# A change to a kernel

A Trainium2 kernel in raw Bass. Each change is traced through the code before it is run; then its result is given, and at the end why.

## The inputs

From the reference program:

~~~python
kernel_name = 'mk_flamingo_gated_d1_seqx_r8_b1fdb4'
~~~

The reference program's inputs, by name, type and shape:

~~~text
x: float32 [4, 512, 128]
ctx_1024: float32 [4, 77, 128]
g_xattn: float32 [1]
g_ffn: float32 [1]
L0_xattn_W_q: float32 [128, 128]
L0_xattn_b_q: float32 [128]
L0_xattn_W_k: float32 [128, 128]
L0_xattn_b_k: float32 [128]
L0_xattn_W_v: float32 [128, 128]
L0_xattn_b_v: float32 [128]
L0_ffn_gate_w: float32 [8, 128]
L0_ffn_gate_up_proj: float32 [8, 1024, 128]
L0_ffn_down_proj: float32 [8, 128, 512]
~~~

## The kernel

This version passes the check below. Parts that the changes do not touch are left out, as marked.

~~~python
from contextlib import ExitStack
import concourse.bass as bass
from concourse import mybir
P = 128
ALU = mybir.AluOpType
ACT = mybir.ActivationFunctionType
AX_X = mybir.AxisListType.X
F32 = mybir.dt.float32
F32R = mybir.dt.float32r
F16 = mybir.dt.float16
I32 = mybir.dt.int32
B, S, D = 4, 512, 128
KEYS = 77
E, FF = 8, 512
TOKENS = B * S
NT = TOKENS // P
IPB = NT // B
TOPK = 2
NS = TOKENS * TOPK // P + E - 1
NSP = NS + 5
ROWS = TOKENS + P
ROW = D + E
FC = FF // P
SCALE = float(D) ** -0.5
EPS = 1e-5
RING = 4
RAW = 3
C_ID, C_TRI, C_ONE, C_IOTA, C_REV, C_IE, C_TOK, C_PIDX = 0, 128, 256, 384, 512, 520, 528, 544
C_W = 545
W_K, W_Q, W_V, W_G, W_BK, W_BQ = 0, 128, 256, 384, 392, 393
W_W = 394
def flamingo_block(nc, x, ctxT, attn_w, b_v, gates, gate_up, down, consts, out):
    ctx = ExitStack()
    with ctx:
        def sb(name, shape, dt=F32):
            return ctx.enter_context(nc.sbuf_tensor(name, shape, dt))
        def sem(name):
            return ctx.enter_context(nc.semaphore(name))
        table = nc.dram_tensor("token_table", [ROWS, ROW], F32, kind="Internal").ap()
        cst = sb("cst", [P, C_W])
        aw = sb("aw", [P, W_W])
        cxT = sb("cxT", [P, B * KEYS])
        bv = sb("bv", [1, D])
        gts = sb("gts", [P, 2])
        tg = sb("tg", [P, 2])
        xin = sb("xin", [P, NT, D])
        gu_raw = sb("gu_raw", [P, RAW, 2 * FF])
        gu_hi = sb("gu_hi", [P, E * 2 * FF], F32R)
# ... lines 49 to 51 left out
        dn_v = dn[:, :].rearrange("p (e c h d) -> p e c h d", e=E, c=FC, h=2)
        ident = cst[:, C_ID:C_ID + P]
        kT = sb("kT", [P, B * KEYS])
        kkT = sb("kkT", [P, B * KEYS])
        crow = sb("crow", [1, B * KEYS])
        vv = sb("vv", [KEYS, B * D])
        st = sb("st", [P, NT, 6])
        ln = sb("ln", [P, 8, NT])
        lni = sb("lni", [P, 2, NT], I32)
        xn = sb("xn", [P, 2, IPB, D])
        xnT = sb("xnT", [P, 2, IPB * P])
        pr = sb("pr", [P, 2, IPB, KEYS])
        prT = sb("prT", [KEYS, 2, IPB * P])
        mx = sb("mx", [P, NT])
# ... lines 66 to 68 left out
        x1 = sb("x1", [P, NT, D])
        tab = sb("tab", [P, NT, ROW])
        hT = sb("hT", [P, 2, IPB * P])
        zpad = sb("zpad", [P, ROW])
        lg = sb("lg", [P, NT, E])
        lg2 = sb("lg2", [P, NT, E])
        eq = sb("eq", [P, NT, E])
        top = sb("top", [P, 2, NT])
        key = sb("key", [P, 2, NT])
        oh = sb("oh", [P, TOPK, NT, E])
        gap = sb("gap", [P, NT])
        ex = sb("ex", [P, NT])
        wt = sb("wt", [P, TOPK, NT])
        den = sb("den", [P, NT])
        cew = sb("cew", [P, TOPK, NT, E])
# ... lines 84 to 92 left out
        pos_i = sb("pos_i", [P, 3, TOPK * NT], I32)
        posq = sb("posq", [P, TOPK * NT])
        poss = sb("poss", [P, TOPK * NT])
        ohq = sb("ohq", [P, TOPK * NT, P], F16)
        ohs = xin[:, :, :].rearrange("p j d -> p (j d)")[:, 0:TOPK * NT * NS].rearrange(
            "p (n s) -> p n s", s=NS)
        oht = sb("oht", [P, TOPK * NT, NS], F16)
# ... lines 100 to 112 left out
        sg = xn[:, :, :, :].rearrange("p q i d -> p q (i d)")
# ... lines 114 to 116 left out
        ys = sb("ys", [P, RING, D])
        ps = [ctx.enter_context(nc.psum_tensor(f"ps{i}", [P, 512], F32)) for i in range(8)]
        s_cst = sem("s_cst")
        s_aw = sem("s_aw")
        s_xin = [sem(f"s_xin{b}") for b in range(B)]
        s_raw = [sem(f"s_raw{e}") for e in range(E)]
        s_whi = [sem(f"s_whi{e}") for e in range(E)]
        s_wlo = sem("s_wlo")
        s_tg = sem("s_tg")
        s_kp = sem("s_kp")
        s_ks = sem("s_ks")
        s_dve = sem("s_dve")
        s_st = sem("s_st")
        s_xn = sem("s_xn")
        s_xnTp = sem("s_xnTp")
        s_xnT = sem("s_xnT")
        s_sc = sem("s_sc")
        s_nm = sem("s_nm")
        s_pr = sem("s_pr")
        s_prTp = sem("s_prTp")
        s_prT = sem("s_prT")
        s_pv = sem("s_pv")
        s_x1 = sem("s_x1")
        s_h = sem("s_h")
        s_hTp = sem("s_hTp")
        s_hT = sem("s_hT")
# ... lines 143 to 145 left out
        s_ce = sem("s_ce")
# ... lines 147 to 149 left out
        s_ohs = sem("s_ohs")
        s_oht = sem("s_oht")
        s_ohq = sem("s_ohq")
# ... lines 153 to 181 left out
        def in_steps(eng, step):
            for t in range(-2, FULL0):
                step(t, t % RING)
            with eng.Fori(FULL0, FULL1, RING) as i:
                for u in range(RING):
                    step(i + u, (FULL0 + u) % RING)
            for t in range(FULL1, NS + 3):
                step(t, t % RING)
        def tile_is(t, ahead):
            return not isinstance(t, int) or 0 <= t + ahead < NS
        def gathered(t, r):
            return (t - r) * 4 + 16
        @block.sync
        def _(sp):
            for b in range(B):
                sp.dma_start(xin[:, b * IPB:(b + 1) * IPB, :], x_v[b]).then_inc(s_xin[b], 16)
            for e in range(E):
                if e >= RAW:
                    sp.wait_ge(s_wlo, 2 * (e - RAW + 1))
                sp.dma_start(gu_raw[:, e % RAW, :],
                             gate_up[:, e * 2 * FF:(e + 1) * 2 * FF]).then_inc(s_raw[e], 16)
                sp.dma_start(dn_raw[:, e % RAW, :],
                             down[:, e * FF:(e + 1) * FF]).then_inc(s_raw[e], 16)
            sp.wait_ge(s_zp, 1)
            sp.dma_start(table[TOKENS:ROWS, :], zpad[:, :]).then_inc(s_tab, 16)
            sp.dma_start(out[TOKENS:ROWS, :], zpad[:, 0:D]).then_inc(s_out, 16)
            for b in range(B):
                sp.wait_ge(s_x1, b + 1)
                sp.dma_start(out_v[b], x1[:, b * IPB:(b + 1) * IPB, :]).then_inc(s_out, 16)
            sp.wait_ge(s_ce, 1)
            for b in range(B):
                sp.dma_start(table_v[b], tab[:, b * IPB:(b + 1) * IPB, :]).then_inc(s_tab, 16)
            sp.wait_ge(s_out, 16 * (B + 1))
            sp.wait_ge(s_sca, 16 * NS)
        @block.gpsimd
        def _(pool):
            nc.gpsimd.memset(zpad[:, :], 0.0).then_inc(s_zp, 1)
            for e in range(E):
                g0, g1, d0, d1 = e * 2 * FF, (e + 1) * 2 * FF, e * FF, (e + 1) * FF
                pool.dma_start(gu_hi[:, g0:g1], gate_up[:, g0:g1]).then_inc(s_whi[e], 16)
                pool.dma_start(dn_v[:, e, :, 0, :],
                               down[:, d0:d1].rearrange("p (c d) -> p c d", c=FC)).then_inc(s_whi[e], 16)
            for e in range(E):
                g0, g1 = e * 2 * FF, (e + 1) * 2 * FF
                pool.wait_ge(s_raw[e], 32)
                pool.wait_ge(s_whi[e], 32)
                nc.gpsimd.tensor_tensor(gu_lo[:, g0:g1], gu_raw[:, e % RAW, :],
                                        gu_hi[:, g0:g1].bitcast(F32), ALU.subtract).then_inc(s_wlo, 1)
                nc.gpsimd.tensor_tensor(dn_v[:, e, :, 1, :],
                                        dn_raw[:, e % RAW, :].rearrange("p (c d) -> p c d", c=FC),
                                        dn_v[:, e, :, 0, :].bitcast(F32), ALU.subtract).then_inc(s_wlo, 1)
            pool.wait_ge(s_ohs, 1)
            tok = cst[:, C_TOK:C_TOK + NT].unsqueeze(1).unsqueeze(3)
            for k in range(TOPK):
                a, z = k * NT, (k + 1) * NT
                nc.gpsimd.tensor_tensor(oht[:, a:z, :], ohs[:, a:z, :],
                                        cst[:, C_TOK:C_TOK + NT].unsqueeze(2).broadcast_to([P, NT, NS]),
                                        ALU.mult).then_inc(s_oht, 1)
            LAG = 6
            def index_for_gather(t, r):
                if not isinstance(t, int) or t >= RING:
                    pool.wait_ge(s_g[r], gathered(t - RING, r))
                    nc.gpsimd.tensor_copy(gidx[:, r:r + 1], idx[:, bass.ds(t, 1)]).then_inc(s_gi, 1)
                else:
                    nc.gpsimd.tensor_copy(gidx[:, r:r + 1], idx[:, t:t + 1]).then_inc(s_gi0, 1)
            def index_for_scatter(t, r):
                nc.gpsimd.tensor_copy(sidx[:, r:r + 1], idx[:, bass.ds(t, 1)]).then_inc(s_si, 1)
            def gather(t, r):
                if not isinstance(t, int) or t >= RING:
# ... lines 251 to 261 left out
            def scatter(t, r):
                pool.wait_ge(s_y, t + 1)
                if not isinstance(t, int) or t > 0:
                    pool.wait_ge(s_sca, t * 16)
                if not isinstance(t, int) or t + 1 < NS:
                    index_for_scatter(t + 1, (r + 1) % RING)
                pool.wait_ge(s_out, 16 * (B + 1))
                pool.wait_ge(s_si, t + 1)
                pool.indirect_dma_start(out[:, :], bass.IndirectOffsetOnAxis(sidx[:, r:r + 1], 0),
                                        ys[:, r, :], None, compute_op=ALU.add).then_inc(s_sca, 16)
# ... lines 272 to 289 left out
        def _(act_e):
            act_e.dma_start(cst[:, :], consts).then_inc(s_cst, 16)
            act_e.dma_start(aw[:, :], attn_w).then_inc(s_aw, 16)
            act_e.dma_start(cxT[:, :], ctxT).then_inc(s_aw, 16)
            act_e.dma_start(bv[:, :], b_v).then_inc(s_aw, 16)
            act_e.dma_start(gts[:, :], gates.partition_broadcast(P)).then_inc(s_aw, 16)
            act_e.wait_ge(s_aw, 64)
            nc.scalar.activation(tg[:, :], gts[:, :], ACT.Tanh).then_inc(s_tg, 1)
            act_e.wait_ge(s_kp, 1)
            nc.scalar.activation(kT[:, :], ps[0][:, 0:B * KEYS], ACT.Identity,
                                 bias=aw[:, W_BK:W_BK + 1]).then_inc(s_ks, 1)
            act_e.wait_ge(s_kp, 2)
            nc.scalar.copy(kkT[:, :], ps[1][:, 0:B * KEYS]).then_inc(s_ks, 1)
            nc.scalar.copy(crow[:, :], ps[2][0:1, 0:B * KEYS]).then_inc(s_ks, 1)
            nc.scalar.copy(vv[:, :], ps[3][0:KEYS, :]).then_inc(s_ks, 1)
            def probs(b):
                act_e.wait_ge(s_nm, b + 1)
                if b >= 2:
                    act_e.wait_ge(s_prTp, b - 1)
                for i in range(IPB):
                    j = b * IPB + i
                    last = nc.scalar.activation(pr[:, b % 2, i, :], ps[2 + b % 2][:, i * KEYS:(i + 1) * KEYS],
                                                ACT.Exp, bias=nmx[:, j:j + 1], scale=SCALE,
                                                accum_out=sm[:, j:j + 1])
                last.then_inc(s_pr, 1)
            def xn_out(b):
                act_e.wait_ge(s_xnTp, b + 1)
                if b >= 2:
                    act_e.wait_ge(s_sc, b - 1)
                nc.scalar.copy(xnT[:, b % 2, :], ps[b % 2][:, :]).then_inc(s_xnT, 1)
            def prT_out(b):
                act_e.wait_ge(s_prTp, b + 1)
                if b >= 2:
                    act_e.wait_ge(s_pv, b - 1)
                nc.scalar.copy(prT[:, b % 2, :], ps[4 + b % 2][0:KEYS, :]).then_inc(s_prT, 1)
            for b in range(B + 1):
                if b < B:
                    xn_out(b)
                if b >= 1:
                    prT_out(b - 1)
                if b < B:
                    probs(b)
            for b in range(B):
                act_e.wait_ge(s_hTp, b + 1)
                if b >= 2:
                    act_e.wait_ge(s_lg, b - 1)
                nc.scalar.copy(hT[:, b % 2, :], ps[b % 2][:, :]).then_inc(s_hT, 1)
            act_e.wait_ge(s_gap, 1)
            nc.scalar.activation(ex[:, :], gap[:, :], ACT.Exp).then_inc(s_ex, 1)
            nc.scalar.preload_act_table(ACT.Silu)
            def step(t, r):
                q = r % 2
                if tile_is(t, 0):
                    act_e.wait_ge(s_up, t + 1)
                    nc.scalar.activation(sg[:, q, :], ps[2 * q][:, :], ACT.Silu).then_inc(s_silu, 1)
                if tile_is(t, -1):
                    act_e.wait_ge(s_aT, t)
                    nc.scalar.copy(ahi[:, 1 - q, :], ps[5 - q][:, :]).then_inc(s_ahi, 1)
                if tile_is(t, -2):
                    rr = (r - 2) % RING
# ... lines 350 to 354 left out
                if tile_is(t, 2):
                    act_e.wait_ge(s_xT, t + 3)
                    nc.scalar.copy(xhi[:, q, :], ps[7][:, q * P:(q + 1) * P]).then_inc(s_xhi, 1)
            in_steps(act_e, step)
        @block.vector
        def _(dve):
            done = [0]
            def link(ins):
                done[0] += 1
                ins.then_inc(s_dve, 1)
                dve.wait_ge(s_dve, done[0])
            V = nc.vector
            def rstd(tiles, m_out, r_out):
                n = tiles.stop - tiles.start
                me, qe, mo, qo = (st[:, tiles, c] for c in (1, 2, 4, 5))
                dif, qq, d2, y, t1, t2 = (ln[:, c, 0:n] for c in range(2, 8))
                V.tensor_tensor(t1, me, mo, ALU.add)
                V.tensor_tensor(dif, me, mo, ALU.subtract)
                link(V.tensor_tensor(qq, qe, qo, ALU.add))
                V.tensor_scalar(m_out, t1, 0.5, None, ALU.mult)
                link(V.scalar_tensor_tensor(d2, dif, 0.25, dif, ALU.mult, ALU.mult))
                link(V.scalar_tensor_tensor(t2, qq, 1.0 / D, d2, ALU.mult, ALU.add))
                var = d2
                link(V.tensor_scalar(var, t2, EPS, None, ALU.add))
                link(V.tensor_scalar(lni[:, 0, 0:n], var.bitcast(I32), 1, None, ALU.arith_shift_right))
                link(V.tensor_scalar(lni[:, 1, 0:n], lni[:, 0, 0:n], -1.0, float(0x5F3759DF),
                                     ALU.mult, ALU.add))
                y0 = lni[:, 1, 0:n].bitcast(F32)
                for k in range(3):
                    link(V.tensor_tensor(t1, y0, y0, ALU.mult))
                    link(V.scalar_tensor_tensor(t2, t1, -0.5, var, ALU.mult, ALU.mult))
                    dst = r_out if k == 2 else y
                    link(V.scalar_tensor_tensor(dst, t2, 1.5, y0, ALU.add, ALU.mult))
                    y0 = y
# ... lines 389 to 392 left out
            for b in range(B):
                dve.wait_ge(s_xin[b], 16)
                for i in range(IPB):
                    j = b * IPB + i
                    last = V.bn_stats(st[:, j, :], xin[:, j, :])
            link(last)
            rstd(slice(0, NT), ln[:, 0, :], ln[:, 1, :])
            def norm(b):
                if b >= 2:
                    dve.wait_ge(s_xnTp, b - 1)
                for i in range(IPB):
                    j = b * IPB + i
                    last = V.tensor_scalar(xn[:, b % 2, i, :], xin[:, j, :], ln[:, 0, j:j + 1],
                                           ln[:, 1, j:j + 1], ALU.subtract, ALU.mult)
                last.then_inc(s_xn, 1)
            def negmax(b):
                a, z = b * IPB, (b + 1) * IPB
                dve.wait_ge(s_sc, b + 1)
                link(V.tensor_reduce(mx[:, a:z], ps[2 + b % 2][:, 0:IPB * KEYS]
                                     .rearrange("p (i k) -> p i k", k=KEYS), AX_X, ALU.max))
                V.tensor_scalar(nmx[:, a:z], mx[:, a:z], -SCALE, None, ALU.mult).then_inc(s_nm, 1)
            def residual(b):
                a, z = b * IPB, (b + 1) * IPB
                dve.wait_ge(s_pr, b + 1)
                link(V.reciprocal(sm[:, a:z], sm[:, a:z]))
                link(V.tensor_scalar(rsm[:, a:z], sm[:, a:z], tg[:, 0:1], None, ALU.mult))
                dve.wait_ge(s_pv, b + 1)
                for i in range(IPB):
                    j = a + i
                    last = V.scalar_tensor_tensor(x1[:, j, :], ps[6 + b % 2][:, i * D:(i + 1) * D],
                                                  rsm[:, j:j + 1], xin[:, j, :], ALU.mult, ALU.add)
                last.then_inc(s_x1, 1)
                dve.wait_ge(s_x1, b + 1)
                for i in range(IPB):
                    last = V.bn_stats(st[:, a + i, :], x1[:, a + i, :])
                link(last)
            dve.wait_ge(s_tg, 1)
            norm(0)
            norm(1)
            for b in range(B):
                negmax(b)
                if b + 2 < B:
                    norm(b + 2)
                if b >= 1:
                    residual(b - 1)
            residual(B - 1)
            rstd(slice(0, NT), ln[:, 0, :], ln[:, 1, :])
            for b in range(B):
                for i in range(IPB):
                    j = b * IPB + i
                    last = V.tensor_scalar(tab[:, j, 0:D], x1[:, j, :], ln[:, 0, j:j + 1],
                                           ln[:, 1, j:j + 1], ALU.subtract, ALU.mult)
                last.then_inc(s_h, 1)
            def over_e(a):
                return a.unsqueeze(2).broadcast_to([P, NT, E])
            rev = cst[:, C_REV:C_REV + E].unsqueeze(1).broadcast_to([P, NT, E])
            dve.wait_ge(s_lg, B)
            link(V.tensor_copy(lg[:, :, :], ps[2][:, 0:NT * E].rearrange("p (j e) -> p j e", e=E)))
            src = lg
            for k in range(TOPK):
                link(V.tensor_reduce(top[:, k, :], src[:, :, :], AX_X, ALU.max))
                link(V.tensor_tensor(eq[:, :, :], src[:, :, :], over_e(top[:, k, :]), ALU.is_equal))
# ... lines 455 to 457 left out
                if k == 0:
                    link(V.scalar_tensor_tensor(lg2[:, :, :], oh[:, 0, :, :], -3.0e38, lg[:, :, :],
                                                ALU.mult, ALU.add))
                    src = lg2
            V.tensor_tensor(gap[:, :], top[:, 1, :], top[:, 0, :], ALU.subtract).then_inc(s_gap, 1)
            link(V.tensor_tensor(sel[:, :, :], oh[:, 0, :, :], oh[:, 1, :, :], ALU.add))
            H = 64
            cur = sel[:, :, :].rearrange("p j e -> p (j e)")
            W = NT * E
            link(V.tensor_copy(pf[:, 0, H:H + W], cur))
            for n, sh in enumerate((8, 16, 32, 64)):
                a, z = n % 2, 1 - n % 2
                ins = V.tensor_tensor(pf[:, z, H:H + W], pf[:, a, H:H + W], pf[:, a, H - sh:H + W - sh], ALU.add)
                if sh == 64:
                    ins.then_inc(s_cnt, 1)
                else:
                    link(ins)
            dve.wait_ge(s_ex, 1)
            link(V.tensor_scalar(den[:, :], ex[:, :], 1.0, None, ALU.add))
            link(V.reciprocal(den[:, :], den[:, :]))
            link(V.tensor_scalar(wt[:, 0, :], den[:, :], tg[:, 1:2], None, ALU.mult))
            link(V.tensor_tensor(wt[:, 1, :], wt[:, 0, :], ex[:, :], ALU.mult))
            V.tensor_tensor(cew[:, 0, :, :], oh[:, 0, :, :], over_e(wt[:, 0, :]), ALU.mult)
            link(V.tensor_tensor(cew[:, 1, :, :], oh[:, 1, :, :], over_e(wt[:, 1, :]), ALU.mult))
            V.tensor_tensor(tab[:, :, D:ROW], cew[:, 0, :, :], cew[:, 1, :, :], ALU.add).then_inc(s_ce, 1)
            dve.wait_ge(s_np, 1)
            below, total = ps[3][:, 0:E], ps[3][:, E:2 * E]
            link(V.tensor_scalar(cnt_i[:, 0, :], total, float(P - 1), None, ALU.add))
# ... lines 486 to 505 left out
            V.tensor_copy(posq[:, :], pos_i[:, 1, :])
            link(V.tensor_copy(poss[:, :], pos_i[:, 2, :]))
            KJ = TOPK * NT
            V.tensor_tensor(ohs[:, :, :], cst[:, C_IOTA:C_IOTA + NS].unsqueeze(1).broadcast_to([P, KJ, NS]),
                            poss[:, :].unsqueeze(2).broadcast_to([P, KJ, NS]), ALU.is_equal).then_inc(s_ohs, 1)
            for k in range(TOPK):
                a, z = k * NT, (k + 1) * NT
                V.tensor_tensor(ohq[:, a:z, :], cst[:, C_IOTA:C_IOTA + P].unsqueeze(1).broadcast_to([P, NT, P]),
                                posq[:, a:z].unsqueeze(2).broadcast_to([P, NT, P]),
                                ALU.is_equal).then_inc(s_ohq, 1)
            dve.wait_ge(s_idp, 1)
            link(V.tensor_scalar(padi[:, 0:NS], ps[4][:, 0:NS], 0.0, cst[:, C_PIDX:C_PIDX + 1],
                                 ALU.is_equal, ALU.mult))
            V.scalar_tensor_tensor(idx[:, 0:NS], ps[4][:, 0:NS], float(TOKENS), padi[:, 0:NS],
                                   ALU.add, ALU.add).then_inc(s_idx, 1)
            link(V.tensor_tensor(tcmp[:, :, :],
                                 cst[:, C_IOTA:C_IOTA + NSP].unsqueeze(2).broadcast_to([P, NSP, E]),
# ... lines 523 to 530 left out
            def step(t, r):
# ... lines 532 to 544 left out
                if tile_is(t, 2):
# ... lines 546 to 550 left out
                    V.tensor_tensor(wp[:, rr, :], gx[:, rr, D:ROW],
                                    ohe[:, bass.ds(t + 2, 1), :].rearrange("p a e -> p (a e)"),
                                    ALU.mult).then_inc(s_wp, 1)
                    dve.wait_ge(s_wp, t + 3)
                    if not isinstance(t, int) or t - 2 >= 0:
                        dve.wait_ge(s_y, t - 1)
                    V.tensor_reduce(wsel[:, rr:rr + 1], wp[:, rr, :], AX_X, ALU.add).then_inc(s_ws, 1)
            in_steps(dve, step)
        @block.tensor
        def _(pe):
            T = nc.tensor
            pe.wait_ge(s_aw, 64)
            pe.wait_ge(s_cst, 16)
            T.matmul(ps[0][:, 0:B * KEYS], aw[:, W_K:W_K + D], cxT[:, :], start=True, stop=True).then_inc(s_kp, 1)
            pe.wait_ge(s_ks, 1)
            T.matmul(ps[1][:, 0:B * KEYS], aw[:, W_Q:W_Q + D], kT[:, :], start=True, stop=True)
            T.matmul(ps[2][0:1, 0:B * KEYS], aw[:, W_BQ:W_BQ + 1], kT[:, :], start=True, stop=True)
            for b in range(B):
                o = ps[3][0:KEYS, b * D:(b + 1) * D]
                T.matmul(o, cxT[:, b * KEYS:(b + 1) * KEYS], aw[:, W_V:W_V + D], start=True, stop=False)
                last = T.matmul(o, cst[0:1, C_ONE:C_ONE + KEYS], bv[0:1, :], start=False, stop=True)
            last.then_inc(s_kp, 1)
            def flip(b, src, bank, done, n=P):
                for i in range(IPB):
                    last = T.transpose(ps[bank][0:n, i * P:(i + 1) * P], src[:, b % 2, i, :], ident)
                last.then_inc(done, 1)
            def scores(b):
                pe.wait_ge(s_xnT, b + 1)
                if b >= 2:
                    pe.wait_ge(s_pr, b - 1)
                for i in range(IPB):
                    o = ps[2 + b % 2][:, i * KEYS:(i + 1) * KEYS]
                    T.matmul(o, cst[0:1, C_ONE:C_ONE + P], crow[0:1, b * KEYS:(b + 1) * KEYS],
                             start=True, stop=False)
                    last = T.matmul(o, xnT[:, b % 2, i * P:(i + 1) * P], kkT[:, b * KEYS:(b + 1) * KEYS],
                                    start=False, stop=True)
                last.then_inc(s_sc, 1)
            def context(b):
                pe.wait_ge(s_prT, b + 1)
                if b >= 2:
                    pe.wait_ge(s_x1, b - 1)
                for i in range(IPB):
                    last = T.matmul(ps[6 + b % 2][:, i * D:(i + 1) * D], prT[:, b % 2, i * P:(i + 1) * P],
                                    vv[:, b * D:(b + 1) * D], start=True, stop=True)
                last.then_inc(s_pv, 1)
            pe.wait_ge(s_ks, 4)
            for b in range(B + 1):
                if b < B:
                    pe.wait_ge(s_xn, b + 1)
                    if b >= 2:
                        pe.wait_ge(s_xnT, b - 1)
                    flip(b, xn, b % 2, s_xnTp)
                    scores(b)
                if b >= 1:
                    pe.wait_ge(s_pr, b)
                    if b >= 3:
                        pe.wait_ge(s_prT, b - 2)
                    flip(b - 1, pr, 4 + (b - 1) % 2, s_prTp, KEYS)
                    context(b - 1)
            for b in range(B):
                pe.wait_ge(s_h, b + 1)
                if b >= 2:
                    pe.wait_ge(s_hT, b - 1)
# ... lines 614 to 616 left out
                pe.wait_ge(s_hT, b + 1)
# ... lines 618 to 622 left out
            pe.wait_ge(s_cnt, 1)
            per_part = pf[:, 0, 64 + (NT - 1) * E:64 + NT * E]
            T.matmul(ps[3][:, 0:E], cst[:, C_TRI:C_TRI + P], per_part, start=True, stop=True)
            T.matmul(ps[3][:, E:2 * E], cst[:, C_ONE:C_ONE + P], per_part, start=True, stop=True).then_inc(s_np, 1)
            KJ = TOPK * NT
            for n in range(KJ):
                if n % NT == 0:
                    pe.wait_ge(s_ohq, n // NT + 1)
                    pe.wait_ge(s_oht, n // NT + 1)
                last = T.matmul(ps[4][:, 0:NS], ohq[:, n, :], oht[:, n, :], start=(n == 0), stop=(n == KJ - 1))
# ... lines 633 to 680 left out
_INS = ["x", "ctxT", "attn_w", "b_v", "gates", "gate_up", "down", "consts"]
def kernel(**inputs):
# ... lines 683 to 688 left out
    consts = _np.zeros((P, C_W), f32)
# ... lines 690 to 715 left out
    for name in _INS:
        v = arrays[f"in_{name}_dram"]
        args.append(nc.dram_tensor(f"in_{name}_dram", v.shape, _mybir.dt.from_np(v.dtype), kind="ExternalInput").ap())
    args.append(nc.dram_tensor("out_0_dram", (ROWS, D), _mybir.dt.from_np(_np.dtype("float32")),
# ... lines 720 to 724 left out
~~~

## The check

Each version is built for the chip and then run in the instruction-level simulator with its race detector on. The run must end, and the outputs must be finite and agree with the reference within bounds. A version can fail by a data race, a semaphore race, a deadlock, NaN or inf, wrong values, a read of memory that it has not written, or a refusal by the build. The simulator fills memory that was never written with NaN and refuses most reads of bytes that still belong to an earlier tile.

## Change 1, to the kernel above

~~~diff
--- before.py
+++ after.py
@@ -25,6 +25,8 @@
 EPS = 1e-5
 RING = 4
 RAW = 3
+WARM = 10
+EPD = 2
 C_ID, C_TRI, C_ONE, C_IOTA, C_REV, C_IE, C_TOK, C_PIDX = 0, 128, 256, 384, 512, 520, 528, 544
 C_W = 545
 W_K, W_Q, W_V, W_G, W_BK, W_BQ = 0, 128, 256, 384, 392, 393
@@ -51,6 +53,7 @@
         dn = sb("dn", [P, E * FC * 2 * P], F32R)
         dn_v = dn[:, :].rearrange("p (e c h d) -> p e c h d", e=E, c=FC, h=2)
         ident = cst[:, C_ID:C_ID + P]
+        warm = sb("warm", [P, FF], F16)
         kT = sb("kT", [P, B * KEYS])
         kkT = sb("kkT", [P, B * KEYS])
         crow = sb("crow", [1, B * KEYS])
@@ -58,10 +61,10 @@
         st = sb("st", [P, NT, 6])
         ln = sb("ln", [P, 8, NT])
         lni = sb("lni", [P, 2, NT], I32)
-        xn = sb("xn", [P, 2, IPB, D])
         xnT = sb("xnT", [P, 2, IPB * P])
         pr = sb("pr", [P, 2, IPB, KEYS])
         prT = sb("prT", [KEYS, 2, IPB * P])
+        mean2 = sb("mean2", [P, NT])
         mx = sb("mx", [P, NT])
         nmx = sb("nmx", [P, NT])
         sm = sb("sm", [P, NT])
@@ -70,7 +73,6 @@
         tab = sb("tab", [P, NT, ROW])
         hT = sb("hT", [P, 2, IPB * P])
         zpad = sb("zpad", [P, ROW])
-        lg = sb("lg", [P, NT, E])
         lg2 = sb("lg2", [P, NT, E])
         eq = sb("eq", [P, NT, E])
         top = sb("top", [P, 2, NT])
@@ -91,12 +93,13 @@
         pos3 = sb("pos3", [P, TOPK, NT, E])
         pos = sb("pos", [P, TOPK * NT])
         pos_i = sb("pos_i", [P, 3, TOPK * NT], I32)
-        posq = sb("posq", [P, TOPK * NT])
-        poss = sb("poss", [P, TOPK * NT])
-        ohq = sb("ohq", [P, TOPK * NT, P], F16)
-        ohs = xin[:, :, :].rearrange("p j d -> p (j d)")[:, 0:TOPK * NT * NS].rearrange(
-            "p (n s) -> p n s", s=NS)
-        oht = sb("oht", [P, TOPK * NT, NS], F16)
+        posq = sb("posq", [P, TOPK, NT], F16)
+        poss = sb("poss", [P, TOPK, NT], F16)
+        iota16 = sb("iota16", [P, P, NT], F16)
+        tok16 = sb("tok16", [P, NT], F16)
+        ohq = sb("ohq", [P, TOPK, P, NT], F16)
+        ohs = sb("ohs", [P, TOPK, NS, NT], F16)
+        oht = sb("oht", [P, TOPK, NS, NT], F16)
         padi = sb("padi", [P, NSP])
         idx = sb("idx", [P, NSP], I32)
         tcmp = sb("tcmp", [P, NSP, E])
@@ -110,23 +113,30 @@
         wsel = sb("wsel", [P, RING])
         xhi = sb("xhi", [P, 2, P], F32R)
         xlo = sb("xlo", [P, 2, P], F32R)
-        sg = xn[:, :, :, :].rearrange("p q i d -> p q (i d)")
+        sg = xin[:, :, :].rearrange("p j d -> p (j d)")[:, 0:2 * FF].rearrange("p (q f) -> p q f", q=2)
         act = xnT
         ahi = sb("ahi", [P, 2, FF], F32R)
         alo = sb("alo", [P, 2, FF], F32R)
-        ys = sb("ys", [P, RING, D])
+        ys = xin[:, NT // 2:NT // 2 + RING, :]
         ps = [ctx.enter_context(nc.psum_tensor(f"ps{i}", [P, 512], F32)) for i in range(8)]
         s_cst = sem("s_cst")
         s_aw = sem("s_aw")
         s_xin = [sem(f"s_xin{b}") for b in range(B)]
         s_raw = [sem(f"s_raw{e}") for e in range(E)]
-        s_whi = [sem(f"s_whi{e}") for e in range(E)]
+        s_whi = [sem(f"s_whi{n}") for n in range(E // EPD)]
         s_wlo = sem("s_wlo")
+        s_tgd = sem("s_tgd")
         s_tg = sem("s_tg")
         s_kp = sem("s_kp")
         s_ks = sem("s_ks")
         s_dve = sem("s_dve")
         s_st = sem("s_st")
+        s_ln1 = sem("s_ln1")
+        s_ln2 = sem("s_ln2")
+        s_warm = sem("s_warm")
+        s_io = sem("s_io")
+        s_den = sem("s_den")
+        s_wt = sem("s_wt")
         s_xn = sem("s_xn")
         s_xnTp = sem("s_xnTp")
         s_xnT = sem("s_xnT")
@@ -195,6 +205,8 @@
         def _(sp):
             for b in range(B):
                 sp.dma_start(xin[:, b * IPB:(b + 1) * IPB, :], x_v[b]).then_inc(s_xin[b], 16)
+            sp.wait_ge(s_cst, 16)
+            sp.wait_ge(s_xin[B - 1], 16)
             for e in range(E):
                 if e >= RAW:
                     sp.wait_ge(s_wlo, 2 * (e - RAW + 1))
@@ -209,35 +221,48 @@
                 sp.wait_ge(s_x1, b + 1)
                 sp.dma_start(out_v[b], x1[:, b * IPB:(b + 1) * IPB, :]).then_inc(s_out, 16)
             sp.wait_ge(s_ce, 1)
+            sp.wait_ge(s_h, B)
             for b in range(B):
                 sp.dma_start(table_v[b], tab[:, b * IPB:(b + 1) * IPB, :]).then_inc(s_tab, 16)
             sp.wait_ge(s_out, 16 * (B + 1))
             sp.wait_ge(s_sca, 16 * NS)
         @block.gpsimd
         def _(pool):
+            nc.gpsimd.memset(warm[:, :], 0.0).then_inc(s_warm, 1)
             nc.gpsimd.memset(zpad[:, :], 0.0).then_inc(s_zp, 1)
-            for e in range(E):
-                g0, g1, d0, d1 = e * 2 * FF, (e + 1) * 2 * FF, e * FF, (e + 1) * FF
-                pool.dma_start(gu_hi[:, g0:g1], gate_up[:, g0:g1]).then_inc(s_whi[e], 16)
-                pool.dma_start(dn_v[:, e, :, 0, :],
-                               down[:, d0:d1].rearrange("p (c d) -> p c d", c=FC)).then_inc(s_whi[e], 16)
+            pool.wait_ge(s_ln1, 1)
+            for j in range(NT):
+                ins = nc.gpsimd.tensor_scalar(tab[:, j, 0:D], xin[:, j, :], ln[:, 0, j:j + 1],
+                                              ln[:, 1, j:j + 1], ALU.subtract, ALU.mult)
+                if j % IPB == IPB - 1:
+                    ins.then_inc(s_xn, 1)
+            for n in range(E // EPD):
+                g0, g1 = n * EPD * 2 * FF, (n + 1) * EPD * 2 * FF
+                d0, d1 = n * EPD * FF, (n + 1) * EPD * FF
+                pool.dma_start(gu_hi[:, g0:g1], gate_up[:, g0:g1]).then_inc(s_whi[n], 16)
+                pool.dma_start(dn_v[:, n * EPD:(n + 1) * EPD, :, 0, :].rearrange("p e c d -> p (e c) d"),
+                               down[:, d0:d1].rearrange("p (c d) -> p c d", d=P)).then_inc(s_whi[n], 16)
             for e in range(E):
                 g0, g1 = e * 2 * FF, (e + 1) * 2 * FF
                 pool.wait_ge(s_raw[e], 32)
-                pool.wait_ge(s_whi[e], 32)
+                pool.wait_ge(s_whi[e // EPD], 32)
                 nc.gpsimd.tensor_tensor(gu_lo[:, g0:g1], gu_raw[:, e % RAW, :],
                                         gu_hi[:, g0:g1].bitcast(F32), ALU.subtract).then_inc(s_wlo, 1)
                 nc.gpsimd.tensor_tensor(dn_v[:, e, :, 1, :],
                                         dn_raw[:, e % RAW, :].rearrange("p (c d) -> p c d", c=FC),
                                         dn_v[:, e, :, 0, :].bitcast(F32), ALU.subtract).then_inc(s_wlo, 1)
-            pool.wait_ge(s_ohs, 1)
-            tok = cst[:, C_TOK:C_TOK + NT].unsqueeze(1).unsqueeze(3)
+            pool.wait_ge(s_den, 1)
+            nc.gpsimd.tensor_scalar(wt[:, 0, :], den[:, :], tg[:, 1:2], None, ALU.mult).then_inc(s_wt, 1)
+            pool.wait_ge(s_wt, 1)
+            nc.gpsimd.tensor_tensor(wt[:, 1, :], wt[:, 0, :], ex[:, :], ALU.mult).then_inc(s_wt, 1)
             for k in range(TOPK):
-                a, z = k * NT, (k + 1) * NT
-                nc.gpsimd.tensor_tensor(oht[:, a:z, :], ohs[:, a:z, :],
-                                        cst[:, C_TOK:C_TOK + NT].unsqueeze(2).broadcast_to([P, NT, NS]),
-                                        ALU.mult).then_inc(s_oht, 1)
-            LAG = 6
+                pool.wait_ge(s_wt, k + 1)
+                nc.gpsimd.tensor_tensor(cew[:, k, :, :], oh[:, k, :, :],
+                                        wt[:, k, :].unsqueeze(2).broadcast_to([P, NT, E]),
+                                        ALU.mult).then_inc(s_wt, 1)
+            pool.wait_ge(s_wt, 4)
+            nc.gpsimd.tensor_tensor(tab[:, :, D:ROW], cew[:, 0, :, :], cew[:, 1, :, :], ALU.add).then_inc(s_ce, 1)
+            LAG = 5
             def index_for_gather(t, r):
                 if not isinstance(t, int) or t >= RING:
                     pool.wait_ge(s_g[r], gathered(t - RING, r))
@@ -288,52 +313,67 @@
                 scatter(t - LAG, (t - LAG) % RING)
         @block.scalar
         def _(act_e):
-            act_e.dma_start(cst[:, :], consts).then_inc(s_cst, 16)
             act_e.dma_start(aw[:, :], attn_w).then_inc(s_aw, 16)
             act_e.dma_start(cxT[:, :], ctxT).then_inc(s_aw, 16)
             act_e.dma_start(bv[:, :], b_v).then_inc(s_aw, 16)
-            act_e.dma_start(gts[:, :], gates.partition_broadcast(P)).then_inc(s_aw, 16)
-            act_e.wait_ge(s_aw, 64)
-            nc.scalar.activation(tg[:, :], gts[:, :], ACT.Tanh).then_inc(s_tg, 1)
+            act_e.dma_start(cst[:, :], consts).then_inc(s_cst, 16)
+            act_e.dma_start(gts[:, :], gates.partition_broadcast(P)).then_inc(s_tgd, 16)
             act_e.wait_ge(s_kp, 1)
             nc.scalar.activation(kT[:, :], ps[0][:, 0:B * KEYS], ACT.Identity,
                                  bias=aw[:, W_BK:W_BK + 1]).then_inc(s_ks, 1)
             act_e.wait_ge(s_kp, 2)
             nc.scalar.copy(kkT[:, :], ps[1][:, 0:B * KEYS]).then_inc(s_ks, 1)
             nc.scalar.copy(crow[:, :], ps[2][0:1, 0:B * KEYS]).then_inc(s_ks, 1)
+            act_e.wait_ge(s_kp, 3)
             nc.scalar.copy(vv[:, :], ps[3][0:KEYS, :]).then_inc(s_ks, 1)
+            act_e.wait_ge(s_tgd, 16)
+            nc.scalar.activation(tg[:, :], gts[:, :], ACT.Tanh).then_inc(s_tg, 1)
+            def xn_out(b):
+                act_e.wait_ge(s_xnTp, b + 1)
+                nc.scalar.copy(xnT[:, b % 2, :], ps[b % 2][:, :]).then_inc(s_xnT, 1)
             def probs(b):
                 act_e.wait_ge(s_nm, b + 1)
-                if b >= 2:
-                    act_e.wait_ge(s_prTp, b - 1)
                 for i in range(IPB):
                     j = b * IPB + i
                     last = nc.scalar.activation(pr[:, b % 2, i, :], ps[2 + b % 2][:, i * KEYS:(i + 1) * KEYS],
                                                 ACT.Exp, bias=nmx[:, j:j + 1], scale=SCALE,
                                                 accum_out=sm[:, j:j + 1])
                 last.then_inc(s_pr, 1)
-            def xn_out(b):
-                act_e.wait_ge(s_xnTp, b + 1)
-                if b >= 2:
-                    act_e.wait_ge(s_sc, b - 1)
-                nc.scalar.copy(xnT[:, b % 2, :], ps[b % 2][:, :]).then_inc(s_xnT, 1)
             def prT_out(b):
                 act_e.wait_ge(s_prTp, b + 1)
-                if b >= 2:
-                    act_e.wait_ge(s_pv, b - 1)
                 nc.scalar.copy(prT[:, b % 2, :], ps[4 + b % 2][0:KEYS, :]).then_inc(s_prT, 1)
-            for b in range(B + 1):
-                if b < B:
-                    xn_out(b)
-                if b >= 1:
-                    prT_out(b - 1)
-                if b < B:
-                    probs(b)
-            for b in range(B):
+            def second_norm(b):
+                act_e.wait_ge(s_ln2, b // 2 + 1)
+                for i in range(IPB):
+                    j = b * IPB + i
+                    last = nc.scalar.activation(tab[:, j, 0:D], x1[:, j, :], ACT.Identity,
+                                                bias=ln[:, 1, j:j + 1], scale=ln[:, 0, j:j + 1])
+                last.then_inc(s_h, 1)
+            def hT_out(b):
                 act_e.wait_ge(s_hTp, b + 1)
                 if b >= 2:
                     act_e.wait_ge(s_lg, b - 1)
                 nc.scalar.copy(hT[:, b % 2, :], ps[b % 2][:, :]).then_inc(s_hT, 1)
+            for n in range(B + 2):
+                if n < B:
+                    xn_out(n)
+                if 0 <= n - 2:
+                    prT_out(n - 2)
+                if 0 <= n - 1 < B:
+                    probs(n - 1)
+                if n == 0:
+                    act_e.wait_ge(s_cst, 16)
+                    nc.scalar.copy(iota16[:, :, :], cst[:, C_IOTA:C_IOTA + P].unsqueeze(2)
+                                   .broadcast_to([P, P, NT])).then_inc(s_io, 1)
+                    nc.scalar.copy(tok16[:, :], cst[:, C_TOK:C_TOK + NT]).then_inc(s_io, 1)
+            second_norm(0)
+            second_norm(1)
+            hT_out(0)
+            hT_out(1)
+            second_norm(2)
+            hT_out(2)
+            second_norm(3)
+            hT_out(3)
             act_e.wait_ge(s_gap, 1)
             nc.scalar.activation(ex[:, :], gap[:, :], ACT.Exp).then_inc(s_ex, 1)
             nc.scalar.preload_act_table(ACT.Silu)
@@ -364,7 +404,7 @@
                 ins.then_inc(s_dve, 1)
                 dve.wait_ge(s_dve, done[0])
             V = nc.vector
-            def rstd(tiles, m_out, r_out):
+            def rstd(tiles, m_out, r_out, ready=None):
                 n = tiles.stop - tiles.start
                 me, qe, mo, qo = (st[:, tiles, c] for c in (1, 2, 4, 5))
                 dif, qq, d2, y, t1, t2 = (ln[:, c, 0:n] for c in range(2, 8))
@@ -384,7 +424,11 @@
                     link(V.tensor_tensor(t1, y0, y0, ALU.mult))
                     link(V.scalar_tensor_tensor(t2, t1, -0.5, var, ALU.mult, ALU.mult))
                     dst = r_out if k == 2 else y
-                    link(V.scalar_tensor_tensor(dst, t2, 1.5, y0, ALU.add, ALU.mult))
+                    ins = V.scalar_tensor_tensor(dst, t2, 1.5, y0, ALU.add, ALU.mult)
+                    if k == 2 and ready is not None:
+                        ins.then_inc(ready, 1)
+                    else:
+                        link(ins)
                     y0 = y
             V.memset(pf[:, :, 0:64], 0.0)
             V.memset(ct[:, :, 0:8], 0.0)
@@ -396,15 +440,7 @@
                     j = b * IPB + i
                     last = V.bn_stats(st[:, j, :], xin[:, j, :])
             link(last)
-            rstd(slice(0, NT), ln[:, 0, :], ln[:, 1, :])
-            def norm(b):
-                if b >= 2:
-                    dve.wait_ge(s_xnTp, b - 1)
-                for i in range(IPB):
-                    j = b * IPB + i
-                    last = V.tensor_scalar(xn[:, b % 2, i, :], xin[:, j, :], ln[:, 0, j:j + 1],
-                                           ln[:, 1, j:j + 1], ALU.subtract, ALU.mult)
-                last.then_inc(s_xn, 1)
+            rstd(slice(0, NT), ln[:, 0, :], ln[:, 1, :], s_ln1)
             def negmax(b):
                 a, z = b * IPB, (b + 1) * IPB
                 dve.wait_ge(s_sc, b + 1)
@@ -426,39 +462,38 @@
                 for i in range(IPB):
                     last = V.bn_stats(st[:, a + i, :], x1[:, a + i, :])
                 link(last)
-            dve.wait_ge(s_tg, 1)
-            norm(0)
-            norm(1)
-            for b in range(B):
-                negmax(b)
-                if b + 2 < B:
-                    norm(b + 2)
-                if b >= 1:
-                    residual(b - 1)
-            residual(B - 1)
-            rstd(slice(0, NT), ln[:, 0, :], ln[:, 1, :])
-            for b in range(B):
-                for i in range(IPB):
-                    j = b * IPB + i
-                    last = V.tensor_scalar(tab[:, j, 0:D], x1[:, j, :], ln[:, 0, j:j + 1],
-                                           ln[:, 1, j:j + 1], ALU.subtract, ALU.mult)
-                last.then_inc(s_h, 1)
+            def second_stats(half):
+                a, z = half * NT // 2, (half + 1) * NT // 2
+                rstd(slice(a, z), mean2[:, a:z], ln[:, 0, a:z])
+                V.scalar_tensor_tensor(ln[:, 1, a:z], mean2[:, a:z], -1.0, ln[:, 0, a:z],
+                                       ALU.mult, ALU.mult).then_inc(s_ln2, 1)
+            for n in range(1, B + 3):
+                if n - 1 < B:
+                    negmax(n - 1)
+                if n == 3:
+                    dve.wait_ge(s_tg, 1)
+                if n == 5:
+                    dve.wait_ge(s_xn, B)
+                    second_stats(0)
+                if n - 3 >= 0:
+                    residual(n - 3)
+            second_stats(1)
             def over_e(a):
                 return a.unsqueeze(2).broadcast_to([P, NT, E])
             rev = cst[:, C_REV:C_REV + E].unsqueeze(1).broadcast_to([P, NT, E])
             dve.wait_ge(s_lg, B)
-            link(V.tensor_copy(lg[:, :, :], ps[2][:, 0:NT * E].rearrange("p (j e) -> p j e", e=E)))
+            lg = ps[2][:, 0:NT * E].rearrange("p (j e) -> p j e", e=E)
             src = lg
             for k in range(TOPK):
-                link(V.tensor_reduce(top[:, k, :], src[:, :, :], AX_X, ALU.max))
-                link(V.tensor_tensor(eq[:, :, :], src[:, :, :], over_e(top[:, k, :]), ALU.is_equal))
+                link(V.tensor_reduce(top[:, k, :], src, AX_X, ALU.max))
+                link(V.tensor_tensor(eq[:, :, :], src, over_e(top[:, k, :]), ALU.is_equal))
                 link(V.tensor_tensor(eq[:, :, :], eq[:, :, :], rev, ALU.mult))
                 link(V.tensor_reduce(key[:, k, :], eq[:, :, :], AX_X, ALU.max))
                 link(V.tensor_tensor(oh[:, k, :, :], rev, over_e(key[:, k, :]), ALU.is_equal))
                 if k == 0:
-                    link(V.scalar_tensor_tensor(lg2[:, :, :], oh[:, 0, :, :], -3.0e38, lg[:, :, :],
+                    link(V.scalar_tensor_tensor(lg2[:, :, :], oh[:, 0, :, :], -3.0e38, lg,
                                                 ALU.mult, ALU.add))
-                    src = lg2
+                    src = lg2[:, :, :]
             V.tensor_tensor(gap[:, :], top[:, 1, :], top[:, 0, :], ALU.subtract).then_inc(s_gap, 1)
             link(V.tensor_tensor(sel[:, :, :], oh[:, 0, :, :], oh[:, 1, :, :], ALU.add))
             H = 64
@@ -474,12 +509,7 @@
                     link(ins)
             dve.wait_ge(s_ex, 1)
             link(V.tensor_scalar(den[:, :], ex[:, :], 1.0, None, ALU.add))
-            link(V.reciprocal(den[:, :], den[:, :]))
-            link(V.tensor_scalar(wt[:, 0, :], den[:, :], tg[:, 1:2], None, ALU.mult))
-            link(V.tensor_tensor(wt[:, 1, :], wt[:, 0, :], ex[:, :], ALU.mult))
-            V.tensor_tensor(cew[:, 0, :, :], oh[:, 0, :, :], over_e(wt[:, 0, :]), ALU.mult)
-            link(V.tensor_tensor(cew[:, 1, :, :], oh[:, 1, :, :], over_e(wt[:, 1, :]), ALU.mult))
-            V.tensor_tensor(tab[:, :, D:ROW], cew[:, 0, :, :], cew[:, 1, :, :], ALU.add).then_inc(s_ce, 1)
+            V.reciprocal(den[:, :], den[:, :]).then_inc(s_den, 1)
             dve.wait_ge(s_np, 1)
             below, total = ps[3][:, 0:E], ps[3][:, E:2 * E]
             link(V.tensor_scalar(cnt_i[:, 0, :], total, float(P - 1), None, ALU.add))
@@ -503,15 +533,17 @@
             link(V.tensor_copy(pos_i[:, 0, :], pos[:, :]))
             V.tensor_scalar(pos_i[:, 2, :], pos_i[:, 0, :], 7, None, ALU.arith_shift_right)
             link(V.tensor_scalar(pos_i[:, 1, :], pos_i[:, 0, :], P - 1, None, ALU.bitwise_and))
-            V.tensor_copy(posq[:, :], pos_i[:, 1, :])
-            link(V.tensor_copy(poss[:, :], pos_i[:, 2, :]))
-            KJ = TOPK * NT
-            V.tensor_tensor(ohs[:, :, :], cst[:, C_IOTA:C_IOTA + NS].unsqueeze(1).broadcast_to([P, KJ, NS]),
-                            poss[:, :].unsqueeze(2).broadcast_to([P, KJ, NS]), ALU.is_equal).then_inc(s_ohs, 1)
+            kj = "p (k j) -> p k j"
+            V.tensor_copy(posq[:, :, :], pos_i[:, 1, :].rearrange(kj, k=TOPK))
+            link(V.tensor_copy(poss[:, :, :], pos_i[:, 2, :].rearrange(kj, k=TOPK)))
+            dve.wait_ge(s_io, 2)
             for k in range(TOPK):
-                a, z = k * NT, (k + 1) * NT
-                V.tensor_tensor(ohq[:, a:z, :], cst[:, C_IOTA:C_IOTA + P].unsqueeze(1).broadcast_to([P, NT, P]),
-                                posq[:, a:z].unsqueeze(2).broadcast_to([P, NT, P]),
+                link(V.tensor_tensor(ohs[:, k, :, :], iota16[:, 0:NS, :],
+                                     poss[:, k, :].unsqueeze(1).broadcast_to([P, NS, NT]), ALU.is_equal))
+                V.tensor_tensor(oht[:, k, :, :], ohs[:, k, :, :],
+                                tok16[:, :].unsqueeze(1).broadcast_to([P, NS, NT]), ALU.mult).then_inc(s_oht, 1)
+                V.tensor_tensor(ohq[:, k, :, :], iota16[:, :, :],
+                                posq[:, k, :].unsqueeze(1).broadcast_to([P, P, NT]),
                                 ALU.is_equal).then_inc(s_ohq, 1)
             dve.wait_ge(s_idp, 1)
             link(V.tensor_scalar(padi[:, 0:NS], ps[4][:, 0:NS], 0.0, cst[:, C_PIDX:C_PIDX + 1],
@@ -559,32 +591,43 @@
         @block.tensor
         def _(pe):
             T = nc.tensor
-            pe.wait_ge(s_aw, 64)
-            pe.wait_ge(s_cst, 16)
+            pe.wait_ge(s_warm, 1)
+            for n in range(WARM):
+                T.matmul(ps[7][:, :], warm[:, 0:P], warm[:, :], start=True, stop=True)
+            pe.wait_ge(s_aw, 48)
             T.matmul(ps[0][:, 0:B * KEYS], aw[:, W_K:W_K + D], cxT[:, :], start=True, stop=True).then_inc(s_kp, 1)
             pe.wait_ge(s_ks, 1)
             T.matmul(ps[1][:, 0:B * KEYS], aw[:, W_Q:W_Q + D], kT[:, :], start=True, stop=True)
-            T.matmul(ps[2][0:1, 0:B * KEYS], aw[:, W_BQ:W_BQ + 1], kT[:, :], start=True, stop=True)
+            T.matmul(ps[2][0:1, 0:B * KEYS], aw[:, W_BQ:W_BQ + 1], kT[:, :], start=True,
+                     stop=True).then_inc(s_kp, 1)
+            pe.wait_ge(s_cst, 16)
             for b in range(B):
                 o = ps[3][0:KEYS, b * D:(b + 1) * D]
                 T.matmul(o, cxT[:, b * KEYS:(b + 1) * KEYS], aw[:, W_V:W_V + D], start=True, stop=False)
                 last = T.matmul(o, cst[0:1, C_ONE:C_ONE + KEYS], bv[0:1, :], start=False, stop=True)
             last.then_inc(s_kp, 1)
-            def flip(b, src, bank, done, n=P):
-                for i in range(IPB):
-                    last = T.transpose(ps[bank][0:n, i * P:(i + 1) * P], src[:, b % 2, i, :], ident)
-                last.then_inc(done, 1)
+            def flip_x(b):
+                pe.wait_ge(s_xn, b + 1)
+                for i in range(IPB):
+                    last = T.transpose(ps[b % 2][:, i * P:(i + 1) * P], tab[:, b * IPB + i, 0:D], ident)
+                last.then_inc(s_xnTp, 1)
             def scores(b):
+                if b == 0:
+                    pe.wait_ge(s_ks, 4)
                 pe.wait_ge(s_xnT, b + 1)
-                if b >= 2:
-                    pe.wait_ge(s_pr, b - 1)
-                for i in range(IPB):
-                    o = ps[2 + b % 2][:, i * KEYS:(i + 1) * KEYS]
-                    T.matmul(o, cst[0:1, C_ONE:C_ONE + P], crow[0:1, b * KEYS:(b + 1) * KEYS],
-                             start=True, stop=False)
-                    last = T.matmul(o, xnT[:, b % 2, i * P:(i + 1) * P], kkT[:, b * KEYS:(b + 1) * KEYS],
-                                    start=False, stop=True)
+                T.matmul(ps[2 + b % 2][:, 0:IPB * KEYS], cst[0:1, C_ONE:C_ONE + P],
+                         crow[0:1, b * KEYS:(b + 1) * KEYS].unsqueeze(1).broadcast_to([1, IPB, KEYS]),
+                         start=True, stop=False)
+                for i in range(IPB):
+                    last = T.matmul(ps[2 + b % 2][:, i * KEYS:(i + 1) * KEYS],
+                                    xnT[:, b % 2, i * P:(i + 1) * P], kkT[:, b * KEYS:(b + 1) * KEYS],
+                                    start=False, stop=(i == IPB - 1))
                 last.then_inc(s_sc, 1)
+            def flip_probs(b):
+                pe.wait_ge(s_pr, b + 1)
+                for i in range(IPB):
+                    last = T.transpose(ps[4 + b % 2][0:KEYS, i * P:(i + 1) * P], pr[:, b % 2, i, :], ident)
+                last.then_inc(s_prTp, 1)
             def context(b):
                 pe.wait_ge(s_prT, b + 1)
                 if b >= 2:
@@ -593,43 +636,42 @@
                     last = T.matmul(ps[6 + b % 2][:, i * D:(i + 1) * D], prT[:, b % 2, i * P:(i + 1) * P],
                                     vv[:, b * D:(b + 1) * D], start=True, stop=True)
                 last.then_inc(s_pv, 1)
-            pe.wait_ge(s_ks, 4)
-            for b in range(B + 1):
-                if b < B:
-                    pe.wait_ge(s_xn, b + 1)
-                    if b >= 2:
-                        pe.wait_ge(s_xnT, b - 1)
-                    flip(b, xn, b % 2, s_xnTp)
-                    scores(b)
-                if b >= 1:
-                    pe.wait_ge(s_pr, b)
-                    if b >= 3:
-                        pe.wait_ge(s_prT, b - 2)
-                    flip(b - 1, pr, 4 + (b - 1) % 2, s_prTp, KEYS)
-                    context(b - 1)
-            for b in range(B):
+            for n in range(B + 3):
+                if n < B:
+                    flip_x(n)
+                if 0 <= n - 1 < B:
+                    scores(n - 1)
+                if 0 <= n - 2 < B:
+                    flip_probs(n - 2)
+                if 0 <= n - 3:
+                    context(n - 3)
+            def flip_h(b):
                 pe.wait_ge(s_h, b + 1)
-                if b >= 2:
-                    pe.wait_ge(s_hT, b - 1)
                 for i in range(IPB):
                     last = T.transpose(ps[b % 2][:, i * P:(i + 1) * P], tab[:, b * IPB + i, 0:D], ident)
                 last.then_inc(s_hTp, 1)
+            def route(b):
                 pe.wait_ge(s_hT, b + 1)
                 for i in range(IPB):
                     j = b * IPB + i
                     last = T.matmul(ps[2][:, j * E:(j + 1) * E], hT[:, b % 2, i * P:(i + 1) * P],
                                     aw[:, W_G:W_G + E], start=True, stop=True)
                 last.then_inc(s_lg, 1)
+            flip_h(0)
+            for b in range(B):
+                if b + 1 < B:
+                    flip_h(b + 1)
+                route(b)
             pe.wait_ge(s_cnt, 1)
             per_part = pf[:, 0, 64 + (NT - 1) * E:64 + NT * E]
             T.matmul(ps[3][:, 0:E], cst[:, C_TRI:C_TRI + P], per_part, start=True, stop=True)
             T.matmul(ps[3][:, E:2 * E], cst[:, C_ONE:C_ONE + P], per_part, start=True, stop=True).then_inc(s_np, 1)
-            KJ = TOPK * NT
-            for n in range(KJ):
-                if n % NT == 0:
-                    pe.wait_ge(s_ohq, n // NT + 1)
-                    pe.wait_ge(s_oht, n // NT + 1)
-                last = T.matmul(ps[4][:, 0:NS], ohq[:, n, :], oht[:, n, :], start=(n == 0), stop=(n == KJ - 1))
+            for k in range(TOPK):
+                pe.wait_ge(s_oht, k + 1)
+                pe.wait_ge(s_ohq, k + 1)
+                for j in range(NT):
+                    last = T.matmul(ps[4][:, 0:NS], ohq[:, k, :, j], oht[:, k, :, j],
+                                    start=(k == 0 and j == 0), stop=(k == TOPK - 1 and j == NT - 1))
             last.then_inc(s_idp, 1)
             pe.wait_ge(s_te, 1)
             pe.wait_ge(s_wlo, 2 * E)
~~~

### Trace

1. The diff, hunk by hunk.
- Constants `WARM`, `EPD`; new buffers `warm`, `mean2`, `iota16`, `tok16`, own `ohs`; `xn`, `lg` and the separate `ys` go.
- `posq`, `poss`, `ohq`, `oht` become F16 or change layout, with j innermost. `sg` and `ys` become views of `xin`.
- Semaphores: `s_whi` per pair of experts; new `s_tgd`, `s_ln1`, `s_ln2`, `s_warm`, `s_io`, `s_den`, `s_wt`.
- sync: waits before the weight loads; `s_h` before the table store.
- gpsimd: first norm into `tab`, paired casts, `wt` and `cew`, `LAG = 5`.
- scalar: new DMA order, `s_kp` 3, pipelined loop, `second_norm`, fp16 constants.
- vector: `s_ln1`, `second_stats`, `lg` read from `ps[2]`, one-hots in F16.
- tensor: warm matmuls on `ps[7]`, `s_aw` 48, three `s_kp` increments, `flip_x`, merged bias matmul, deeper pipeline, `s_ks` 4 moved into `scores(0)`, new index matmul.

2. Space. Added per partition: `warm` 1024, `mean2` 64, `iota16` 4096, `tok16` 32, `ohs` 2*39*16*2 = 2496 bytes. Removed: `xn` 4096, `lg` 512, `ys` 2048, and 128 from `posq` and `poss`. Net growth is about 930 bytes; the total cannot be formed from the printed lines.

3. First norm. Does Pool read `ln` and `xin` ready? `rstd(..., s_ln1)` puts the increment on the last write of `ln[:, 1]`; `ln[:, 0]` was written earlier, followed by linked instructions. `pool.wait_ge(s_ln1, 1)` closes it, and DVE had waited for every `s_xin[b]`. Each Pool instruction uses only same-partition data, so the Q7 cores need no order among themselves.

4. `tab[:, j, 0:D]` is then overwritten by `second_norm`. Have the PE transposes finished reading? ACT's `xn_out(3)` waits `s_xnTp` 4, and it precedes `second_norm(0)`. Also `dve.wait_ge(s_xn, B)` precedes `second_stats(0)`, so Pool has finished with `ln[:, 0]` and `ln[:, 1]` before they are replaced.

5. `second_stats(0)` runs at n=5, after `residual(0)` and `residual(1)`, so stats for tiles 0 to 7 exist. `second_stats(1)` follows `residual(3)`. Its temporaries are rows 2 to 7 of `ln`; ACT reads rows 0 and 1, columns 0 to 7, while the second half writes columns 8 to 15. Disjoint.

6. PE setup and its banks. PE issues K into `ps[0]` (`s_kp` 1), waits `s_ks` 1, then writes `ps[1]` and `ps[2]` (`s_kp` 2), waits `s_cst`, writes `ps[3]` (`s_kp` 3). ACT reads them: `kT` from `ps[0]` (`s_ks` 1), `nc.scalar.copy(kkT[:, :], ps[1][:, 0:B * KEYS])` (2), `crow` from `ps[2]` (3), `vv` from `ps[3]` (4). Formerly `pe.wait_ge(s_ks, 4)` stood in front of the loop. Which bank writes now precede it?
- n=0: `flip_x(0)` writes `ps[0]`; the earlier wait for `s_ks` 1 shows that the `kT` read is over. Closed.
- n=1: `flip_x(1)` comes before `scores(0)`, and the `s_ks` 4 wait sits inside `scores(0)`. `flip_x(1)` has only `pe.wait_ge(s_xn, b + 1)`, that is `s_xn` 2. It writes `ps[1][:, 0:512]`, covering the 308 columns that ACT copies into `kkT`.

7. Does another chain order that copy before `flip_x(1)`? `s_xn` comes from Pool, which waited for `s_ln1`; that comes from DVE, which waited for `s_xin`, filled by SP. DVE's first wait on ACT in the printed lines is `s_tg` at n=3. Two setup lines of DVE before the `s_xin` loop are left out. PE's own waits up to `flip_x(1)` are `s_warm`, `s_aw`, `s_ks` 1, `s_cst`, `s_xn` 1 and 2. None carries `s_ks` 2. So the ACT read of `ps[1]` and the PE transpose into it are unordered; both lie in the same bank and quadrants. The Trainium skill's PSUM page says a TensorE write beside a ScalarE read of one bank and quadrant is a collision, with no arbitration by the hardware. Timing may put the copy first, but no semaphore does. This one stays open.

8. `scores(0)` on `ps[2]` and `scores(1)` on `ps[3]` follow `s_ks` 4, so `crow` and `vv` are safe.

9. Middle trip, n=2: `flip_x(2)` writes `ps[0]` read by `xn_out(0)`; `scores(0)` waited `s_xnT` 1. n=3: `flip_x(3)` on `ps[1]`, and `scores(1)` waited `s_xnT` 2. `scores(2)` overwrites `ps[2]`; `flip_probs(0)` at n=2 waited `s_pr` 1. At n=4, `flip_probs(2)` overwrites `ps[4]`; `context(0)` waited `s_prT` 1. All ordered.

10. ACT's removed waits. `xn_out(2)` rewrites `xnT[:, 0]`: it waits `s_xnTp` 3, set by `flip_x(2)`, issued behind `scores(0)`, and the Trainium skill's TensorE page has matmuls complete in program order. `probs(2)` rewrites `pr[:, 0]` after `prT_out(1)` saw `s_prTp` 2. `prT_out(2)` needs `s_prTp` 3, behind `context(0)`. Closed.

11. Could the pipeline lock? ACT n=1 `probs(0)` needs `s_nm` 1, from `negmax(0)`, from `scores(0)` at PE n=1. ACT n=2 needs `flip_x(2)`, then `flip_probs(0)`, both at PE n=2. DVE n=3 `residual(0)` needs `context(0)` at PE n=3, which needs `prT_out(0)` from ACT n=2. The last trip, `context(3)` at n=6, needs `prT_out(3)` at ACT n=5 and `s_x1` 2 from DVE n=4. No cycle. The routing part: `flip_h(2)` needs `second_norm(2)`, which follows `second_stats(1)`; `hT_out(2)` needs `s_lg` 1 from `route(0)`. It advances.

12. Merged bias matmul. One `start=True` over 308 columns, then four accumulating matmuls over 77 each. Bits cleared and set once per bank, so each adds bias plus product. The values hold.

13. Gate weights on Pool: `s_wt` goes 1, 2, 3, 4, all on Pool and elementwise; `s_ce` follows `s_wt` 4. SP waits both `s_ce` and `s_h` 4 before storing `tab`. `tg` is ready through DVE's `s_tg` wait and `s_den`.

14. One-hots: `s_io` 2 guards `iota16` and `tok16`; `ohs` is linked before `oht`. Integers up to 127 are exact in F16, and `oht` held the token values in F16 already. `lg` in PSUM is the only PSUM input of each DVE instruction.

15. `sg` occupies `xin` tiles 0 to 7, `ys` tiles 8 to 11. ACT reaches `sg` after `s_gap`, behind every `residual` read. The `ys` writer and the gather details are partly left out.

16. Ranking. The only fault found is in steps 6 and 7: the wait for `s_ks` 4 moved past `flip_x(1)`, leaving the `kkT` read of `ps[1]` unordered with the transpose. It is met early, before any output. The forecast is a data race on that bank, with some doubt for timing that always favours the copy.

Verdict before the run: it fails with a data race (chance of passing: 22 in 100).

### Result

The version failed with a data race.

~~~text
PsumBankConflict: PSUM bank conflict (core 0): PE WRITE(ps1) and the earlier Activation READ(ps1) both use PSUM bank 1, partitions 0-31, and nothing orders them: the earlier instruction is Activation instruction #7 and engine PE is only synchronized with Activation instructions through #6.
Prior Instruction I-493 : ACT TensorCopy wait:S[s_kp]>=2 out=[dt.float32@kkT_set:[[308, 128], [1, 308]]] in=[dt.float32@ps1_set:[[512, 128], [1, 308]]]  update:S[s_ks]++1
Current Instruction I-1333 :  PE Matmult wait:S[s_xn]>=2 out=[dt.float32@ps1_set:[[512, 128], [1, 128]]] in=[dt.float32@cst_set:[[545, 128], [1, 128]], dt.float32@tab_set+544:[[2176, 128], [1, 128]]] start_tensor_calc=True stop_tensor_calc=True is_transpose=True tile_size=(128, 128) tile_position=(0, 0) 
~~~

## Trying a fix

Steps 6 and 7 found this: I-1333, waiting only for `s_xn` 2, is `flip_x(1)`; I-493, Activation #7, is the `kkT` copy. Its own update makes `s_ks` 2, while PE knows Activation only through #6. The repair tried here makes `flip_x(1)` wait for that count.

~~~diff
--- before.py
+++ after.py
@@ -608,4 +608,6 @@
             last.then_inc(s_kp, 1)
             def flip_x(b):
+                if b == 1:
+                    pe.wait_ge(s_ks, 2)
                 pe.wait_ge(s_xn, b + 1)
                 for i in range(IPB):
~~~

Count 2 of `s_ks` is raised by the `kkT` copy itself, so the transpose into `ps[1]` starts after that read. The copy needs only `s_kp` 2, which PE issues earlier, so no cycle arises. The later increments 3 and 4 come from ACT in order behind the counted ones, and `scores(0)` still waits for 4. The printed bank reuses look ordered; the remaining doubt is a second fault in the left-out expert loop, with `LAG = 5` or the `xin` views. Chance of passing: 85 in 100.

The patched version passed the check.

The run confirms that the added wait closes the reported conflict and that the check finds no second fault behind it; the patched version was not run on a chip. The patch cures the fault: `kkT` has left `ps[1]` before the transpose writes there. It gives up only the freedom of `flip_x(1)` to run ahead of that copy. The doubt about left-out lines is settled in the simulator, and the printed lines show no other place to mend.

## Why change 1 failed

In the passing kernel, `pe.wait_ge(s_ks, 4)` stood before the loop, so every setup read of PSUM was over before the first transpose. The change moved it into a stage that a later transpose overtakes.

The deciding rule is the one that the checker applies and the Trainium skill's PSUM page gives: two engines on one bank and quadrant need an order. By that page an actual overlap on a chip raises an error and spoils data, so the missing order is a real hazard, whether or not timing would let it strike.

The trace in hindsight. Steps 6 and 7 decided it and hold. Step 7 left two setup lines of DVE unseen; the message settles that they supply no order with the copy. Step 16 kept a doubt for "timing that always favours the copy"; the result settles that too, because the checker asks for an order, not a likely timing. Step 15's gather and the `ys` writer, and step 14's constant values, rested on left-out lines. The patched version's pass covers them in the simulator, since the patch leaves them alone.

To carry over. When a software pipeline is deepened and a wait moves from before a loop into one of its stages, list every bank and buffer used by the stages that now run ahead of that wait, and find what orders each use after the setup work of another engine that it conflicts with.
